# Convolution tail of the scan kernel: the eight-step Pool batches re-cut into a pipeline that finishes one batch late, with new counts for the closing Vector batch and the output stores

A Trainium2 kernel in raw Bass, reviewed for correctness before it was run.

## The reference

~~~python
import numpy as np
import jax
import jax.numpy as jnp
def _softmax(x, axis=-1):
    return jax.nn.softmax(x, axis=axis)
def _gelu(x):
    return jax.nn.gelu(x, approximate=True)
def _silu(x):
    return jax.nn.silu(x)
def _sigmoid(x):
    return jax.nn.sigmoid(x)
def _layernorm(x, axis=-1, eps=1e-05):
    m = jnp.mean(x, axis=axis, keepdims=True)
    v = jnp.var(x, axis=axis, keepdims=True)
    return (x - m) / jnp.sqrt(v + eps)
def _scatter_add(tgt, idx, src, axis=0):
    return tgt.at[idx].add(src)
def _segment_sum(src, seg, n):
    return jax.ops.segment_sum(src, seg, n)
kernel_name = 'mk_cond_resid_d4_seqx_r4_20ee24'
def setup_inputs(seed: int=0):
    np.random.seed(seed)
    _w = jnp.asarray
    def _rec_inputs():
        import jax
        import jax.numpy as jnp
        _rk = jax.random.key(seed)
        x = -0.0003929 + 0.9999 * jax.random.normal(jax.random.fold_in(_rk, 1), (4, 512, 512), jnp.float32)
        _lenS = 512 - jax.random.randint(jax.random.fold_in(_rk, 7), (4,), 0, max(1, 512 // 4) + 1, jnp.int32)
        _lenS2 = 512 - jax.random.randint(jax.random.fold_in(_rk, 8), (4,), 0, max(1, 512 // 4) + 1, jnp.int32)
        cond_2048 = 0.00782532 + 1.00527 * jax.random.normal(jax.random.fold_in(_rk, 11), (4, 512), jnp.float32)
        return (x, cond_2048)
    x, cond_2048 = _rec_inputs()
    def _L0_cond_setup():
        import jax, jax.numpy as jnp
        import numpy as np
        HEADS = 16
        EPS = 1e-06
        def _rms_norm(x, g):
            xf = x.astype(jnp.float32)
            y = xf * jax.lax.rsqrt(jnp.mean(xf * xf, axis=-1, keepdims=True) + EPS)
            return y.astype(x.dtype) * g
        key = jax.random.key(seed)
        ks = jax.random.split(key, 6)
        b, n, dim, emb_dim = (4, 512, 512, 512)
        d_head = dim // HEADS
        return {'x': jax.random.normal(ks[0], (b, n, dim), jnp.float32), 'emb': jax.random.normal(ks[1], (b, 1, emb_dim), jnp.float32), 'W_emb': jax.random.normal(ks[2], (emb_dim, 2 * dim), jnp.float32) * emb_dim ** (-0.5), 'b_emb': jnp.zeros((2 * dim,), jnp.float32), 'g_norm': jnp.ones((dim,), jnp.float32), 'W_qkv': jax.random.normal(ks[3], (dim, 3 * dim), jnp.float32) * dim ** (-0.5), 'g_q': jnp.ones((d_head,), jnp.float32), 'g_k': jnp.ones((d_head,), jnp.float32), 'W_out': jax.random.normal(ks[4], (dim, dim), jnp.float32) * dim ** (-0.5)}
    _L0_cond_all = _L0_cond_setup()
    _L0_cond_in = {k: v for k, v in _L0_cond_all.items() if k in ('W_emb', 'b_emb', 'g_norm', 'W_qkv', 'g_q', 'g_k', 'W_out')}
    del _L0_cond_all
    def _L1_cond_setup():
        import jax, jax.numpy as jnp
        import numpy as np
        B, T, D = (16, 128, 512)
        key = jax.random.key(seed)
        k0, k1, k2, k3 = jax.random.split(key, 4)
        scale = 1.0 / np.sqrt(D)
        return {'initial_state': jax.random.normal(k0, (B, D), jnp.float32), 'inputs': jax.random.normal(k1, (B, T, D), jnp.float32), 'W_ih': jax.random.normal(k2, (D, 3 * D), jnp.float32) * scale, 'W_hh': jax.random.normal(k3, (D, 3 * D), jnp.float32) * scale, 'b_ih': jnp.zeros((3 * D,), jnp.float32), 'b_hh': jnp.zeros((3 * D,), jnp.float32)}
    _L1_cond_all = _L1_cond_setup()
    _L1_cond_in = {k: v for k, v in _L1_cond_all.items() if k in ('W_ih', 'W_hh', 'b_ih', 'b_hh')}
    del _L1_cond_all
    def _L2_cond_setup():
        import jax, jax.numpy as jnp
        import numpy as np
        key = jax.random.key(seed)
        k1, k2 = jax.random.split(key)
        B, T, C, K = (4, 1024, 512, 4)
        x = jax.random.normal(k1, (B, T, C), dtype=jnp.float32)
        w = jax.random.normal(k2, (K, 1, C), dtype=jnp.float32) * 0.1
        return {'x': x, 'w': w}
    _L2_cond_all = _L2_cond_setup()
    _L2_cond_in = {k: v for k, v in _L2_cond_all.items() if k in ()}
    del _L2_cond_all
    def _L3_cond_setup():
        import jax, jax.numpy as jnp
        import numpy as np
        key = jax.random.key(seed)
        k1, k2, k3 = jax.random.split(key, 3)
        B, L, D, K = (4, 1024, 512, 4)
        x = jax.random.normal(k1, (B, L, D), dtype=jnp.float32)
        w = jax.random.normal(k2, (K, 1, D), dtype=jnp.float32) * 0.1
        b = jax.random.normal(k3, (D,), dtype=jnp.float32) * 0.1
        return {'x': x, 'w': w, 'b': b}
    _L3_cond_all = _L3_cond_setup()
    _L3_cond_in = {k: v for k, v in _L3_cond_all.items() if k in ('b',)}
    del _L3_cond_all
    return {'x': x, 'cond_2048': cond_2048, 'L0_cond_W_emb': _L0_cond_in['W_emb'], 'L0_cond_b_emb': _L0_cond_in['b_emb'], 'L0_cond_g_norm': _L0_cond_in['g_norm'], 'L0_cond_W_qkv': _L0_cond_in['W_qkv'], 'L0_cond_g_q': _L0_cond_in['g_q'], 'L0_cond_g_k': _L0_cond_in['g_k'], 'L0_cond_W_out': _L0_cond_in['W_out'], 'L1_cond_W_ih': _L1_cond_in['W_ih'], 'L1_cond_W_hh': _L1_cond_in['W_hh'], 'L1_cond_b_ih': _L1_cond_in['b_ih'], 'L1_cond_b_hh': _L1_cond_in['b_hh'], 'L3_cond_b': _L3_cond_in['b']}
def reference(x, cond_2048, L0_cond_W_emb, L0_cond_b_emb, L0_cond_g_norm, L0_cond_W_qkv, L0_cond_g_q, L0_cond_g_k, L0_cond_W_out, L1_cond_W_ih, L1_cond_W_hh, L1_cond_b_ih, L1_cond_b_hh, L3_cond_b):
    import jax
    import jax.numpy as jnp
    def _L0_cond_ref(x, emb, W_emb, b_emb, g_norm, W_qkv, g_q, g_k, W_out):
        import jax, jax.numpy as jnp
        import numpy as np
        HEADS = 16
        EPS = 1e-06
        def _rms_norm(x, g):
            xf = x.astype(jnp.float32)
            y = xf * jax.lax.rsqrt(jnp.mean(xf * xf, axis=-1, keepdims=True) + EPS)
            return y.astype(x.dtype) * g
        b, n, dim = x.shape
        h = HEADS
        d = dim // h
        scale_shift = emb @ W_emb + b_emb
        scale, shift = jnp.split(scale_shift, 2, axis=-1)
        xn = _rms_norm(x, g_norm) * (1.0 + scale) + shift
        qkv = xn @ W_qkv
        qkv = qkv.reshape(b, n, 3, h, d)
        q, k, v = jnp.moveaxis(qkv, 2, 0)
        q = jnp.swapaxes(q, 1, 2)
        k = jnp.swapaxes(k, 1, 2)
        v = jnp.swapaxes(v, 1, 2)
        q = _rms_norm(q, g_q)
        k = _rms_norm(k, g_k)
        logits = jnp.einsum('bhqd,bhkd->bhqk', q, k) * d ** (-0.5)
        attn = jax.nn.softmax(logits, axis=-1)
        o = jnp.einsum('bhqk,bhkd->bhqd', attn, v)
        o = jnp.swapaxes(o, 1, 2).reshape(b, n, dim)
        return o + o @ W_out
    def _L1_cond_ref(initial_state, inputs, W_ih, W_hh, b_ih, b_hh):
        import jax, jax.numpy as jnp
        import numpy as np
        B, T, D = (16, 128, 512)
        def cell(h, x):
            gi = x @ W_ih + b_ih
            gh = h @ W_hh + b_hh
            i_r, i_z, i_n = jnp.split(gi, 3, axis=-1)
            h_r, h_z, h_n = jnp.split(gh, 3, axis=-1)
            r = jax.nn.sigmoid(i_r + h_r)
            z = jax.nn.sigmoid(i_z + h_z)
            n = jnp.tanh(i_n + r * h_n)
            h_new = (1.0 - z) * n + z * h
            return (h_new, h_new)
        xs = jnp.swapaxes(inputs, 0, 1)
        _, hs = jax.lax.scan(cell, initial_state, xs)
        return jnp.swapaxes(hs, 0, 1)
    def _L2_cond_ref(x, w):
        import jax, jax.numpy as jnp
        import numpy as np
        K = w.shape[0]
        C = x.shape[-1]
        y = jax.lax.conv_general_dilated(x, w, window_strides=(1,), padding=[(K - 1, 0)], dimension_numbers=('NHC', 'HIO', 'NHC'), feature_group_count=C)
        return y
    def _L3_cond_ref(x, w, b):
        import jax, jax.numpy as jnp
        import numpy as np
        K = w.shape[0]
        D = x.shape[-1]
        y = jax.lax.conv_general_dilated(x, w, window_strides=(1,), padding=[(K - 1, 0)], feature_group_count=D, dimension_numbers=('NWC', 'WIO', 'NWC'))
        return y + b
    x = x + _L0_cond_ref(x, cond_2048[:, None, :], L0_cond_W_emb, L0_cond_b_emb, L0_cond_g_norm, L0_cond_W_qkv, L0_cond_g_q, L0_cond_g_k, L0_cond_W_out)
    x = x + _L1_cond_ref(cond_2048, x, L1_cond_W_ih, L1_cond_W_hh, L1_cond_b_ih, L1_cond_b_hh)
    x = x + _L2_cond_ref(x, cond_2048[:, None, :])
    x = x + _L3_cond_ref(x, cond_2048[:, None, :], L3_cond_b)
    return x
_drawn_inputs = setup_inputs
def setup_inputs(seed=0):
    import zlib
    import numpy as np
    out = dict(_drawn_inputs(seed))
    spreads = {'L0_cond_b_emb': (0.0, 0.1),
     'L0_cond_g_norm': (1.0, 0.2),
     'L0_cond_g_q': (1.0, 0.6),
     'L0_cond_g_k': (1.0, 0.6),
     'L1_cond_b_ih': (0.0, 0.329),
     'L1_cond_b_hh': (0.0, 0.53)}
    factors = {'L3_cond_b': 8.0}
    for name, (base, spread) in spreads.items():
        noise = np.random.default_rng([zlib.crc32(name.encode()), seed]).standard_normal(out[name].shape)
        drawn = base * np.exp(spread * noise) if base else spread * noise
        out[name] = jnp.asarray(drawn.astype(out[name].dtype))
    for name, factor in factors.items():
        out[name] = (out[name] * factor).astype(out[name].dtype)
    return out
~~~

## The kernel before

This version passed the check below.

Parts that the change does not touch are left out, as marked.

~~~python
import math
import concourse.bass as bass
from concourse import mybir
from contextlib import ExitStack
F32 = mybir.dt.float32
BF16 = mybir.dt.bfloat16
ALU = mybir.AluOpType
ACT = mybir.ActivationFunctionType
AX = mybir.AxisListType
B, T, D, HEADS = 4, 512, 512, 16
P = 128
C = D // P
NG = 4
DH = D // HEADS
TAPS = B
PAD = TAPS - 1
TP = T + PAD
TB = T // P
NI = C * B
EPS = 1e-6
NS = C * B
R_COND, R_GN, R_B3, R_BES, R_BEH, R_BN, R_GQ, R_GK, NR = 0, 4, 5, 6, 7, 8, 9, 10, 11
def build(nc, x, vec, w_emb, w_qk, w_v, w_out, w_rz, w_n, w_hh, b_rz, out):
    with ExitStack() as ctx:
        def sb(name, shape, dt=F32):
            return ctx.enter_context(nc.sbuf_tensor(name, shape, dt))
        def sem(name):
            return ctx.enter_context(nc.semaphore(name))
        ps = ctx.enter_context(nc.psum_tensor("ps", [P, 8 * 512], F32))
# ... lines 30 to 34 left out
        arena = sb("arena", [P, 36608])
        def at(first, n):
            return arena[:, first:first + n]
        used = [0]
# ... lines 39 to 55 left out
        NPT = 3
# ... lines 57 to 78 left out
        PQ, PK, SS, OB = 4, 5, 6, 7
# ... lines 80 to 100 left out
        SLOT, RING, HALF = 384, 16, 8
        ring = at(19456, RING * SLOT).rearrange("p (s n) -> p s n", s=RING)
        gi_d = nc.dram_tensor("gi_d", (T // 32, B, 32, 2 * NG, P), F32).ap()
# ... lines 104 to 108 left out
        UNIT = (("n", 0), ("n", 1), (0, 0), (0, 1), ("n", 2), (1, 0), (1, 1), ("n", 3), (2, 0), (2, 1))
        FINAL, LAST_N = (PQ, PK, 0, 1), (SS, OB, PQ, PK)
        def broadcast(v):
            return v.rearrange("(a n) -> a n", a=1).broadcast_to([P, v.shape[0]])
        def gate_of(c):
            return gi_n.rearrange("p (h b c) t -> p h c b t", h=2, c=2)[:, c // 2, c % 2]
        def load_ring(e, half, first, batches=B):
            slots = slice(HALF * half, HALF * half + HALF)
            for g in range(NG):
# ... lines 118 to 129 left out
        NH = NI // 2
        HS = 3 * NH
# ... lines 132 to 143 left out
        RN, RZ, FA, FN = (0, 1), (2, 3), 4, 5
        N_CLEAR = 8
# ... lines 146 to 162 left out
        with nc.Block() as block:
            @block.sync
            def _(e):
                for c in range(0, 2):
                    e.dma_start(seq_cb[:, c, 0, PAD:TP], x[:, c, 0, :]).then_inc(l_x0[c], 16)
                e.dma_start(vecT[:].rearrange("p c r -> p (c r)"), vec).then_inc(l_vec, 16)
                e.wait_ge(l_emb[1], 16)
# ... lines 170 to 172 left out
                for c in range(2, C):
                    e.dma_start(wqk[:, c].rearrange("p s k n -> p (s k n)"), w_qk[:, c, :]).then_inc(l_qk[c], 16)
                e.dma_start(seq_cb[:, :, 1, PAD:TP], x[:, :, 1, :]).then_inc(l_x[0], 16)
                e.dma_start(wout.rearrange("p k n -> p (k n)"), w_out).then_inc(l_out, 16)
                for b in range(2, B):
                    e.dma_start(seq_cb[:, :, b, PAD:TP], x[:, :, b, :]).then_inc(l_x[b - 1], 16)
                e.dma_start(whh[:].rearrange("p k n -> p (k n)"), w_hh).then_inc(s_whh, 16)
                e.wait_ge(p_v, TB * B)
# ... lines 181 to 205 left out
            def _(e):
                def wait(sem_, n):
                    e.wait_ge(sem_, n)
                    e.sem_inc(s_apart, 1)
                def add_shift(b):
                    for c in range(C):
                        wait(d_xn, C * b + c + 1)
                        e.tensor_scalar(xnT[:, c], xnT[:, c], modT[:, 1, c, b:b + 1], 0.0, ALU.add, ALU.add
                                        ).then_inc(g_xn, 1)
                def add_first(n):
                    wait(a_exp, 8 * n + 4)
                    if n:
                        wait(p_sum, n)
                    e.tensor_tensor(acc, pT[:, (4 * n) % NPT], pT[:, (4 * n + 1) % NPT], ALU.add).then_inc(g_acc, 1)
                def add_third(n):
                    wait(g_acc, 3 * n + 1)
                    wait(a_exp, 8 * n + 6)
                    e.tensor_tensor(acc, acc, pT[:, (4 * n + 2) % NPT], ALU.add).then_inc(g_acc, 1)
                def add_last(n):
                    wait(g_acc, 3 * n + 2)
                    wait(a_exp, 8 * n + 8)
                    e.tensor_tensor(acc, acc, pT[:, (4 * n + 3) % NPT], ALU.add).then_inc(g_acc, 1)
                e.memset(ident[:], 0.0).then_inc(g_const, 1)
                wait(g_const, 1)
                e.affine_select(out=ident[:], in_=ident[:], compare_op=ALU.not_equal, fill=1.0, base=0,
                                pattern=[[-1, P]], channel_multiplier=1).then_inc(g_const, 1)
                e.memset(seq[:, :, 0:PAD], 0.0).then_inc(g_const, 1)
                for n in range(NS):
                    add_first(n)
# ... lines 235 to 240 left out
            def _(e):
                def squares_x(b):
# ... lines 243 to 245 left out
                    for c in range(C):
                        if b == 0:
                            e.wait_ge(l_x0[c], 16)
                        e.activation(xsq[:, c], seq_cb[:, c, b, PAD:TP], ACT.Square).then_inc(a_xsq, 1)
                def rms_x(b):
                    e.wait_ge(p_xs, C * b + C)
# ... lines 252 to 295 left out
                for c in range(2, C):
                    e.dma_start(seq_cb[:, c, 0, PAD:TP], x[:, c, 0, :]).then_inc(l_x0[c], 16)
                for k in range(C):
                    e.dma_start(wemb[:, k].rearrange("p q G n -> p (q G n)"), w_emb[:, 2 * D * k:2 * D * k + 2 * D]
# ... lines 300 to 355 left out
            def _(e):
# ... lines 357 to 399 left out
                def take(u):
# ... lines 401 to 405 left out
                    else:
                        if b == 2 and q == 0:
                            e.wait_ge(g_store[0], P // 32 * 16)
                        part = slice(D * q, D * q + D)
                        e.tensor_tensor(stg[b][:, part], bank[PQ + u % 2], bias_rz[:, part], ALU.add).then_inc(g_take, 1)
                def sum_biases():
                    e.wait_ge(g_bias, 32)
                    e.tensor_tensor(bias_rz, bias_rz, bias_hh, ALU.add).then_inc(g_sum, 1)
                    e.wait_ge(g_sum, 1)
                k = d_const
# ... lines 416 to 436 left out
                e.scalar_tensor_tensor(modT[:, 0], modT[:, 0], 1.0, vecT[:, :, R_GN:R_GN + 1].broadcast_to([P, C, B]),
                                       ALU.add, ALU.mult).then_inc(d_mod, 1)
                e.wait_ge(d_mod, 3)
                scale_x(0)
# ... lines 441 to 450 left out
                for c in range(C):
                    d = wout[:, c, P * c:P * c + P]
                    e.tensor_tensor(d, d, ident[:], ALU.add).then_inc(d_wout, 1)
                for c in range(C):
                    items = slice(B * c, B * c + B)
# ... lines 456 to 510 left out
                for q in range(2):
                    part = slice(D * q, D * q + D)
                    e.wait_ge(g_last, q + 1)
                    e.tensor_tensor(stg[B - 1][:, part], bank[2 + q], bias_rz[:, part], ALU.add).then_inc(g_take, 1)
            @block.tensor
            def _(e):
                def product(dst, w, v, start, stop):
                    for g in range(NG):
                        rows = slice(32 * g, 32 * g + 32)
# ... lines 520 to 555 left out
                def norm(s, n):
# ... lines 557 to 562 left out
                    elif n == 1:
                        e.wait_ge(a_ln[1], 1)
                    else:
                        e.wait_ge(a_rx, 1)
                    e.wait_ge(a_sq[s], n + 1)
                    product(bank[SS], onesb[:], sqb[:, s], True, True).then_inc(p_norm[s], 1)
                def value_tile(n, i, chunks):
                    b, t = v_of(n, i)
                    for k in chunks:
                        if k == 0:
                            if b == 0 and t == 0:
                                e.wait_ge(l_v, 16)
                            if n == -1:
                                e.wait_ge(a_v, i + 1)
                            else:
                                e.wait_ge(a_sq[i], max(n + 3, 2))
                        last = product(bank[PQ + i], xnT[:, k, P * t:P * t + P], wv[:, k], k == 0, k == C - 1)
                        if k == C - 1:
                            last.then_inc(p_v, 1)
                def out_tile(n, i, chunks):
                    b, c = out_of(n, i)
                    for k in chunks:
                        if k == 0:
# ... lines 586 to 589 left out
                            if n + 2 < NS:
                                e.wait_ge(a_sq[i], n + 3)
                            else:
                                free(e, 13 if n == NS else n - 1, i, 0)
                        last = product(bank[PQ + i], wout[:, k, P * c:P * c + P], oT[:, b % 2, k], k == 0, k == C - 1)
                        if k == C - 1:
# ... lines 596 to 601 left out
                def scores(n, j):
# ... lines 603 to 609 left out
                    for g in range(NG):
                        q = slice(32 * g, 32 * g + 32)
                        last = e.matmul(bank[g], qT[q, n % 3, P * j:P * j + P], kT[q, n % 3], start=True, stop=True)
                    last.then_inc(p_s, 1)
                def gates(first, last):
                    rows = slice(PAD, PAD + P)
                    for p in range(first, last):
                        u, k = divmod(p, C)
                        b, q = UNIT[u]
# ... lines 619 to 625 left out
                        if b == "n":
                            done = product(bank[PQ + u % 2][:, 0:3 * P], wn[:, k, P * q:P * q + P], seq[:, B * k:B * k + 3, rows],
                                           k == 0, k == C - 1)
                        else:
                            done = product(bank[PQ + u % 2], seq[:, B * k + b, rows], wrz[:, k, D * q:D * q + D],
                                           k == 0, k == C - 1)
                        if k == C - 1:
                            done.then_inc(g_unit, 1)
                def out_last(c, chunks):
                    for k in chunks:
# ... lines 636 to 639 left out
                        if k == C - 1:
                            e.wait_ge(d_o, NS)
                        done = product(bank[FINAL[c]], wout[:, k, P * c:P * c + P], oT[:, (B - 1) % 2, k], k == 0, k == C - 1)
                    if C - 1 in chunks:
                        done.then_inc(p_out, 1)
                def gates_last():
                    rows = slice(PAD, PAD + P)
                    for q in range(2):
                        for k in range(C):
                            if q == 0:
                                e.wait_ge(d_out, C * (B - 1) + k + 1)
                            done = product(bank[2 + q], seq[:, B * k + B - 1, rows], wrz[:, k, D * q:D * q + D], k == 0, k == C - 1)
                        done.then_inc(g_last, 1)
                    for c in range(C):
                        for k in range(C):
                            done = product(bank[LAST_N[c]][:, 0:P], wn[:, k, P * c:P * c + P], seq[:, B * k + B - 1, rows],
                                           k == 0, k == C - 1)
                        done.then_inc(g_n, 1)
                def turn_tops(n):
                    if n + 1 < NS:
                        e.wait_ge(a_ln[1], n + 2)
                    else:
                        e.wait_ge(a_lsum, n - 1)
                    e.wait_ge(d_top, n + 1)
                    for t in range(TB):
                        last = product(bank[SS][:, P * t:P * t + P], top_h[:, t], ident_h[:], True, True)
                    last.then_inc(p_top, 1)
                def shifted(n, j):
# ... lines 668 to 671 left out
                    for g in range(NG):
                        if g % 2 == 0 and n + 1 < NS:
                            e.wait_ge(d_max, 8 * (n + 1) + 2 * j + g // 2 + 1)
                        q = slice(32 * g, 32 * g + 32)
                        e.matmul(bank[g], kT[q, n % 3, P * j:P * j + P], qT[q, n % 3], start=True, stop=False)
                    for g in range(NG):
                        q = slice(32 * g, 32 * g + 32)
                        last = e.matmul(bank[g], ones_h[q, :], mT[q, :], start=False, stop=True)
                        if g % 2:
                            last.then_inc(p_st, 1)
# ... lines 682 to 695 left out
                def sums(n):
                    e.wait_ge(a_top, min(n + 2, NS))
                    if has_x(n + 1):
                        e.wait_ge(a_rx, 2 * ((n + 1) // 4 + 1) + 1)
                    e.wait_ge(g_acc, 3 * n + (3 if n + 1 < NS else 2))
                    terms = [acc] if n + 1 < NS else [acc, pT[:, (4 * n + 3) % NPT]]
                    for i, src in enumerate(terms):
                        for g in range(NG):
                            last = e.matmul(bank[SS][32 * g:32 * g + 32], ones[:, 0:32], src[:, g], start=i == 0,
                                            stop=i + 1 == len(terms))
                    last.then_inc(p_sum, 1)
# ... lines 707 to 775 left out
                        gates(5 * j - 2, 5 * j)
                    shifted(n, j)
                    gates(5 * j, 5 * j + 3)
                turn_tops(n + 1)
                n = NS - 1
                for j in range(4):
                    if j:
                        gates(16 + 5 * j, 19 + 5 * j)
                    weigh_late(n, j)
                    shifted(n, j)
                    if j < 3:
                        gates(19 + 5 * j - (j == 0), 21 + 5 * j)
                gates(34, C * len(UNIT))
                weigh(n, 2)
                weigh(n, 3)
                sums(n)
                for c in (2, 3, 0, 1):
                    out_last(c, range(C - 1))
                for c in range(C):
                    out_last(c, range(C - 1, C))
                gates_last()
        AW, NW = 114, 55
        CW = 2 * NW
        RZ_AT = [min(AW * j, 2 * D - AW) for j in range(-(-2 * D // AW))]
        N_AT = [min(a, T - NW) for a in range(P, T, NW)]
        RZ_BLOCKS = [(g, first) for g in range(P // 32, T // 32) for first in RZ_AT]
        N_BLOCKS = [(first, c, b) for first in N_AT for c in range(C) for b in (0, 2)]
        BODIES = 2 * len(N_BLOCKS)
        NRZ = len(RZ_BLOCKS)
        assert NRZ <= BODIES and 4 * BODIES <= T
        blk = tile([P, 2, AW])
        used[0] = 7168
        a_fixed = tile([P, C, P])
        a_moving = tile([P, C, AW])
        n_fixed = tile([P, 2, P])
        n_moving = tile([P, 2, CW])
        NB, POOL_OPS, END_OPS = 8, 7, 13
        wide = NB * NI
        s_store, s_end = sem("out_store"), sem("s_end")
        def conv_part(i):
            return prd[:, wide * i:wide * i + wide].rearrange("p (i s) -> p i s", s=NB)
        def along(v):
            return v.rearrange("p (i s) -> p i s", s=1).broadcast_to([P, NI, NB])
        def conv_product(e, src, k, t):
            return e.tensor_tensor(conv_part(k), along(tap[:, k]), src[:, :, bass.ds(t + k, NB)], ALU.mult)
        def conv_halves(e):
            return e.tensor_tensor(prd[:, 4 * wide:6 * wide], prd[:, 0:2 * wide], prd[:, 2 * wide:4 * wide], ALU.add)
        stores = [(P * i, P, 4 * j, 4) for i in range(TB - 1) for j in range(4)]
        stores += [(T - P, 64, 0, NI), (T - 64, 32, 0, NI), (T - 32, 32, 0, NI)]
        def store(e, first, n, item, items):
            if first + n < T:
                e.wait_ge(st["s_pool"], POOL_OPS * ((first + n) // NB))
            else:
                e.wait_ge(s_end, END_OPS)
            e.dma_start(out[:, item:item + items, first:first + n], seq[:, item:item + items, first:first + n]).then_inc(s_store, 16)
        with nc.Block() as block:
            @block.sync
            def _(e):
                def bring_rz(q, v):
                    if q >= NRZ:
                        e.sem_inc(s_apair[v], 32)
                        return
                    g, first = RZ_BLOCKS[q]
                    ks = slice(2 * v, 2 * v + 2)
                    if first == 0:
                        e.dma_start(a_fixed[:, ks, :].rearrange("p k (b t) -> p (k b) t", b=B),
                                    seq[:, 2 * B * v:2 * B * v + 2 * B, PAD + 32 * g:PAD + 32 * g + 32]).then_inc(s_apair[v], 16)
                    else:
                        e.sem_inc(s_apair[v], 16)
                    e.dma_start(a_moving[:, ks, :], wrz[:, ks, first:first + AW]).then_inc(s_apair[v], 16)
                def bring_n(r):
                    first, c, b = N_BLOCKS[r // 2]
                    e.dma_start(n_fixed, wn[:, 2 * (r % 2):2 * (r % 2) + 2, P * c:P * c + P]).then_inc(st["s_npair"], 16)
                    for i in range(2):
                        e.dma_start(n_moving[:, i].rearrange("p (b t) -> p b t", b=2),
                                    seq_cb[:, 2 * (r % 2) + i, b:b + 2, PAD + first:PAD + first + NW]).then_inc(st["s_npair"], 16)
                def keep(q):
                    e.wait_ge(st["s_ataken"], q + 2)
                    g, first = RZ_BLOCKS[q]
                    skip = RZ_AT[-2] + AW - first if first == RZ_AT[-1] else 0
                    rows = gi_d[g].rearrange("b t j n -> (b t) (j n)")
                    e.dma_start(rows[:, first + skip:first + AW], blk[:, q % 2, skip:AW]).then_inc(s_kept[q % 2], 16)
                def next_half(first):
                    if first % 32 == 0 and first >= P:
                        done = len(RZ_AT) * (first // 32 - P // 32 + 1)
                        for i in range(2):
                            e.wait_ge(s_kept[i], 16 * (1 + (done + 1 - i) // 2))
                    e.wait_ge(st["s_seed_z"], 2 * (first - HALF))
                    load_ring(e, first // HALF % 2, first)
                for i in range(2):
                    e.sem_inc(s_kept[i], 16)
# ... lines 867 to 894 left out
            def _(e):
                def step(t, u):
                    def count(v):
                        return v if isinstance(v, int) else e.snap(v)
                    half = (count(2 * t + 1), count(2 * t + 2))
                    h4 = count(2 * t + 4)
                    now = count(t + PAD)
                    def turn_rn(h):
                        e.wait_ge(st["s_rn"], half[h])
# ... lines 904 to 911 left out
                    def scan_n(h):
                        e.wait_ge(st["s_sig"], half[h])
                        e.tensor_tensor_scan(pre[:, h], r_d0[:, h], trn[:, h, 1, 0:2 * NH], 0.0,
                                             ALU.mult, ALU.add).then_inc(st["s_pre"], 1)
                    def scan_h(h):
                        e.wait_ge(st["s_tanh"], half[h])
                        e.tensor_tensor_scan(hb[:, 1 - u, h, 0:HS], z_d0[:, h], hb[:, u, h, 1:HS + 1], 0.0,
                                             ALU.mult, ALU.add).then_inc(st["s_h"], 1)
                    turn_rn(0)
                    turn_z(0)
# ... lines 922 to 927 left out
                    e.wait_ge(st["s_h"], h4)
                    x_now = seq[:, :, bass.ds(now, 1)].rearrange("p (h c b) t -> p h c (b t)", h=2, c=2)
                    e.tensor_tensor(x_now, x_now,
                                    hb[:, 1 - u, :, 0:HS].rearrange("p h (b c s) -> p h c b s", c=2, s=3)[:, :, :, :, 2],
                                    ALU.add).then_inc(st["s_x3"], 1)
                def take_rz(q):
                    e.wait_ge(st["s_rzpart"], 2 * q + 2)
                    if q >= NRZ:
                        e.sem_inc(st["s_ataken"], 1)
                        return
                    first = RZ_BLOCKS[q][1]
                    e.wait_ge(s_kept[q % 2], 16 * (1 + q // 2))
                    e.tensor_tensor(blk[:, q % 2], bank[FA][:, 0:AW], bias_rz[:, first:first + AW], ALU.add
                                    ).then_inc(st["s_ataken"], 1)
                def seed_n(r):
                    if r:
                        e.wait_ge(st["s_nfree"], r)
                    c = N_BLOCKS[r][1]
                    e.tensor_copy(bank[FN][:, 0:CW], vecT[:, c, R_BN:R_BN + 1].broadcast_to([P, CW])).then_inc(st["s_nseed"], 2)
                def take_n(r):
                    first, c, b = N_BLOCKS[r]
                    e.wait_ge(st["s_npart"], 2 * r + 2)
                    e.tensor_copy(gate_of(c)[:, b:b + 2, first:first + NW], bank[FN][:, 0:CW].rearrange("p (b t) -> p b t", b=2)
                                  ).then_inc(st["s_nfree"], 1)
                e.wait_ge(st["s_clear"], N_CLEAR)
                e.sem_inc(st["s_h"], 2)
                e.sem_inc(st["s_ataken"], 1)
                seed_n(0)
                for q in range(BODIES):
                    for v in range(4):
                        step(4 * q + v, v % 2)
                        if v == 0 and q and q % 2 == 0:
                            seed_n(q // 2)
                        if v == 2:
                            take_rz(q)
                        if v == 3 and q % 2 == 1:
                            take_n(q // 2)
                with e.Fori(2 * BODIES, T // 2) as it:
                    for v in range(2):
                        step(it * 2 + v, v)
                t, done = T - NB, s_end
                e.wait_ge(st["s_pool"], POOL_OPS * (T // NB - 1))
                e.wait_ge(st["s_x3"], T)
                for k in range(TAPS):
                    conv_product(e, seq, k, t).then_inc(done, 1)
                e.wait_ge(done, 4)
                conv_halves(e).then_inc(done, 1)
                e.wait_ge(done, 5)
                e.tensor_tensor(seq2[:, :, t + PAD:T + PAD], conv_part(4), conv_part(5), ALU.add).then_inc(done, 1)
                e.wait_ge(done, 6)
                for k in range(TAPS):
                    conv_product(e, seq2, k, t).then_inc(done, 1)
                e.wait_ge(done, 10)
                conv_halves(e).then_inc(done, 1)
                e.wait_ge(done, 11)
                e.tensor_tensor(conv_part(6), conv_part(4), conv_part(5), ALU.add).then_inc(done, 1)
                e.wait_ge(done, 12)
                e.tensor_tensor(seq[:, :, t:T], conv_part(6), along(b3x[:]), ALU.add).then_inc(done, 1)
            @block.scalar
            def _(e):
                e.wait_ge(st["s_clear"], N_CLEAR)
                n_in = trn[:, :, 1, 0:2 * NH].rearrange("p h (i s) -> p h i s", s=2)[:, :, :, 1]
                def bring(t):
                    e.activation(n_in, gi_n[:, :, bass.ds(t, 1)].rearrange("p (h i) a -> p h (i a)", h=2), ACT.Copy)
                def seed_rn(h, s):
                    e.activation(bank[RN[h]][:, 0:P].rearrange("p (q n) -> p q n", q=2),
                                 at(19456 + SLOT * s + 64 * h, 512).rearrange("p (q w) -> p q w", q=2)[:, :, 0:64], ACT.Copy).then_inc(st["s_seed_rn"], 1)
                def seed_z(h, s):
                    e.activation(bank[RZ[h]][:, 0:64], ring[:, s, P + 64 * h:P + 64 * h + 64], ACT.Copy
                                 ).then_inc(st["s_seed_z"], 1)
                e.wait_ge(s_ring[0], 16 * NG)
                e.wait_ge(s_first, 16 * NG)
                for h in range(2):
                    seed_rn(h, 0)
                for h in range(2):
                    seed_z(h, 0)
                bring(0)
                with e.Fori(0, T // RING) as it:
                    for v in range(RING):
                        u = v % 2
                        t = it * RING + v
                        s = (v + 1) % RING
                        half = (e.snap(2 * t + 1), e.snap(2 * t + 2))
                        turned = [e.snap(4 * t + i) for i in (1, 2, 3, 4)]
                        following = e.snap(t + 1)
                        def reset(h):
                            e.wait_ge(st["s_tr"], turned[2 * h])
                            e.activation(r_d0[:, h].rearrange("p (i s) -> p i s", s=2)[:, :, 1],
                                         trn[:, h, 0, 0:2 * NH].rearrange("p (i s) -> p i s", s=2)[:, :, 0],
                                         ACT.Sigmoid).then_inc(st["s_sig"], 1)
                        def update(h):
                            e.wait_ge(st["s_tr"], turned[2 * h + 1])
                            e.activation(z_d0[:, h].rearrange("p (i s) -> p i s", s=3)[:, :, 2], trz[:, h, 0:NH],
                                         ACT.Sigmoid)
# ... lines 1022 to 1026 left out
                        if s % HALF == 0:
                            e.wait_ge(s_ring[s // HALF], (it + (1 if s else 2)) * (16 * NG))
                        reset(0)
                        seed_rn(0, s)
# ... lines 1031 to 1040 left out
            def _(e):
                wv = whh[:].rearrange("p c (q G n) -> p c q G n", q=3, G=NG)
                def step(t, u):
                    half = (e.snap(2 * t + 1), e.snap(2 * t + 2))
                    def products(dst, gates, h, k2):
                        n = len(range(3)[gates]) * 64
                        for k in (2 * k2, 2 * k2 + 1):
                            hv = h_of(u, k // 2).rearrange("p (b c) -> p b c", c=2)[:, :, k % 2]
                            for G in range(NG):
                                last = e.matmul(bank[dst[h]][32 * G:32 * G + B, 0:n], hv,
                                                wv[:, k, gates, G, 64 * h:64 * h + 64],
                                                start=False, stop=k2 == 1 and k == C - 1, skip_group_check=True)
                        return last
                    rn, z = slice(0, 3, 2), slice(1, 2)
                    e.wait_ge(st["s_h"], half[0])
# ... lines 1056 to 1068 left out
                def part_rz(v, q):
                    if v == 0:
                        e.wait_ge(st["s_ataken"], e.snap(q + 1))
                    e.wait_ge(s_apair[v], e.snap(q * 32 + 32))
                    for k in (2 * v, 2 * v + 1):
                        for g in range(NG):
                            rows = slice(32 * g, 32 * g + 32)
                            last = e.matmul(bank[FA][rows, 0:AW], a_fixed[:, k, rows], a_moving[:, k, :],
                                            start=k == 0, stop=k == C - 1)
                    last.then_inc(st["s_rzpart"], 1)
                def part_n(q):
                    e.wait_ge(st["s_nseed"], e.snap(q + 1))
                    e.wait_ge(st["s_npair"], e.snap(q * 48 + 48))
                    for k in range(2):
                        for g in range(NG):
                            rows = slice(32 * g, 32 * g + 32)
                            last = e.matmul(bank[FN][rows, 0:CW], n_fixed[:, k, rows], n_moving[:, k, :],
                                            start=False, stop=k == 1, skip_group_check=True)
                    last.then_inc(st["s_npart"], 1)
                e.wait_ge(st["s_clear"], N_CLEAR)
                with e.Fori(0, BODIES) as it:
                    for v in range(4):
                        step(it * 4 + v, v % 2)
                        if v < 2:
                            part_rz(v, it)
                        elif v == 2:
                            part_n(it)
                with e.Fori(2 * BODIES, T // 2) as it:
                    for v in range(2):
                        step(it * 2 + v, v)
            @block.gpsimd
            def _(e):
                e.wait_ge(st["s_clear"], N_CLEAR)
                s = st["s_pool"]
                def wait(sem_, n):
                    e.wait_ge(sem_, n)
                    e.sem_inc(s_apart, 1)
                with e.Fori(0, T // NB - 1) as it:
                    t = e.snap(it * NB)
                    def let_in(m):
                        wait(st["s_x3"], it * NB + NB + m)
                    let_in(0)
                    conv_product(e, seq, 0, t)
                    conv_product(e, seq, 1, t)
                    let_in(1)
                    conv_product(e, seq, 2, t)
                    conv_product(e, seq, 3, t).then_inc(s, 1)
                    let_in(2)
                    wait(s, it * POOL_OPS + 1)
                    conv_halves(e).then_inc(s, 1)
                    let_in(3)
                    wait(s, it * POOL_OPS + 2)
                    e.tensor_tensor(seq2[:, :, bass.ds(it * NB + PAD, NB)], conv_part(4), conv_part(5), ALU.add).then_inc(s, 1)
                    wait(s, it * POOL_OPS + 3)
                    conv_product(e, seq2, 0, t)
                    let_in(4)
                    conv_product(e, seq2, 1, t)
                    conv_product(e, seq2, 2, t)
                    let_in(5)
                    conv_product(e, seq2, 3, t).then_inc(s, 1)
                    let_in(6)
                    wait(s, it * POOL_OPS + 4)
                    conv_halves(e).then_inc(s, 1)
                    let_in(7)
                    wait(s, it * POOL_OPS + 5)
                    e.tensor_tensor(conv_part(6), conv_part(4), conv_part(5), ALU.add).then_inc(s, 1)
                    wait(s, it * POOL_OPS + 6)
                    e.tensor_tensor(seq[:, :, bass.ds(t, NB)], conv_part(6), along(b3x[:]), ALU.add).then_inc(s, 1)
                    wait(s, it * POOL_OPS + 7)
_INS = ['x', 'cond_2048', 'L0_cond_W_emb', 'L0_cond_b_emb', 'L0_cond_g_norm', 'L0_cond_W_qkv', 'L0_cond_g_q',
        'L0_cond_g_k', 'L0_cond_W_out', 'L1_cond_W_ih', 'L1_cond_W_hh', 'L1_cond_b_ih', 'L1_cond_b_hh', 'L3_cond_b']
def kernel(**inputs):
    import numpy as np
    import concourse.bacc as bacc
    from concourse.bass_utils import run_bass_kernel_spmd
    x, cond, W_emb, b_emb, g_norm, W_qkv, g_q, g_k, W_out, W_ih, W_hh, b_ih, b_hh, b3 = [np.asarray(inputs[n]) for n in _INS]
    def rows(w):
        return w.reshape(C, P, -1).transpose(1, 0, 2)
    def by_group(w):
        return w.reshape(-1, w.shape[-1] // D, C, NG, DH).transpose(0, 1, 3, 2, 4).reshape(w.shape)
    def rz_blocks(w):
        return by_group(w).reshape(-1, 2, NG, P).transpose(0, 2, 1, 3).reshape(w.shape)
    def by_feature(v):
        return v.reshape(C, P).T
    def by_head(g):
        return np.broadcast_to(np.tile(g, NG)[:, None], (P, C))
    columns = [by_feature(cond[b]) for b in range(B)] + [by_feature(g_norm), by_feature(b3)]
    columns += [by_feature(b_emb[0:D]), by_feature(b_emb[D:2 * D]), by_feature(b_ih[2 * D:3 * D])]
    columns += [by_head(g_q), by_head(g_k)]
    qk = rows(W_qkv[:, 0:2 * D]).reshape(P, C, 2, C, P).transpose(0, 3, 2, 1, 4)
    laid = {
        "x": x.transpose(2, 0, 1).reshape(C, P, B, T).transpose(1, 0, 2, 3),
        "vec": np.stack(columns, axis=2).reshape(P, C * NR),
        "w_emb": rows(by_group(W_emb)).reshape(P, -1),
        "w_qk": qk.reshape(P, C, -1),
        "w_v": rows(W_qkv[:, 2 * D:3 * D]).reshape(P, -1),
        "w_out": rows(W_out).reshape(P, -1),
        "w_rz": rows(rz_blocks(W_ih[:, 0:2 * D])).reshape(P, -1),
        "w_n": rows(W_ih[:, 2 * D:3 * D]).reshape(P, -1),
        "w_hh": rows(by_group(W_hh)).reshape(P, -1),
        "b_rz": np.concatenate([rz_blocks(b_ih[None, 0:2 * D]), rz_blocks(b_hh[None, 0:2 * D]), by_group(b_hh[None, 2 * D:3 * D])],
                               axis=1)[0],
    }
    nc = bacc.Bacc("TRN2", target_bir_lowering=False, num_devices=1)
    arrays, args = {}, []
    for name, a in laid.items():
        a = np.ascontiguousarray(a)
        arrays[f"in_{name}"] = a
        args.append(nc.dram_tensor(f"in_{name}", a.shape, mybir.dt.from_np(a.dtype), kind="ExternalInput").ap())
    args.append(nc.dram_tensor("out_0", (P, NI, T), F32, kind="ExternalOutput").ap())
    build(nc, *args)
    r = run_bass_kernel_spmd(nc, [arrays], core_ids=[0])
    return r.results[0]["out_0"].reshape(P, C, B, T).transpose(2, 3, 1, 0).reshape(B, T, D)
~~~

## The change

The Pool engine runs the two causal convolutions over eight time steps at a time beside the GRU scan. The change splits each batch into eight counted stages spread over the eight scan steps, and leaves the last two additions of a batch to the start of the next one, so that Pool works evenly and does not wait at the batch end. The Vector engine's closing batch now starts as soon as the part of `seq2` that it needs is written, while Pool completes its own last batch. The stores wait for the new counts of both engines.

~~~diff
--- before.py
+++ after.py
@@ -808,26 +808,27 @@
         a_fixed = tile([P, C, P])
         a_moving = tile([P, C, AW])
         n_fixed = tile([P, 2, P])
         n_moving = tile([P, 2, CW])
-        NB, POOL_OPS, END_OPS = 8, 7, 13
+        NB, POOL_OPS, END_OPS = 8, 8, 15
         wide = NB * NI
         s_store, s_end = sem("out_store"), sem("s_end")
         def conv_part(i):
             return prd[:, wide * i:wide * i + wide].rearrange("p (i s) -> p i s", s=NB)
         def along(v):
             return v.rearrange("p (i s) -> p i s", s=1).broadcast_to([P, NI, NB])
         def conv_product(e, src, k, t):
             return e.tensor_tensor(conv_part(k), along(tap[:, k]), src[:, :, bass.ds(t + k, NB)], ALU.mult)
-        def conv_halves(e):
-            return e.tensor_tensor(prd[:, 4 * wide:6 * wide], prd[:, 0:2 * wide], prd[:, 2 * wide:4 * wide], ALU.add)
+        def conv_add(e, dst, a, b):
+            return e.tensor_tensor(conv_part(dst), conv_part(a), conv_part(b), ALU.add)
         stores = [(P * i, P, 4 * j, 4) for i in range(TB - 1) for j in range(4)]
         stores += [(T - P, 64, 0, NI), (T - 64, 32, 0, NI), (T - 32, 32, 0, NI)]
         def store(e, first, n, item, items):
             if first + n < T:
-                e.wait_ge(st["s_pool"], POOL_OPS * ((first + n) // NB))
+                e.wait_ge(st["s_pool"], POOL_OPS * ((first + n) // NB) + 2)
             else:
                 e.wait_ge(s_end, END_OPS)
+                e.wait_ge(st["s_pool"], POOL_OPS * (T // NB - 1) + 2)
             e.dma_start(out[:, item:item + items, first:first + n], seq[:, item:item + items, first:first + n]).then_inc(s_store, 16)
         with nc.Block() as block:
             @block.sync
             def _(e):
@@ -965,25 +966,26 @@
                 with e.Fori(2 * BODIES, T // 2) as it:
                     for v in range(2):
                         step(it * 2 + v, v)
                 t, done = T - NB, s_end
-                e.wait_ge(st["s_pool"], POOL_OPS * (T // NB - 1))
+                e.wait_ge(st["s_pool"], POOL_OPS * (T // NB - 2) + 5)
                 e.wait_ge(st["s_x3"], T)
-                for k in range(TAPS):
-                    conv_product(e, seq, k, t).then_inc(done, 1)
-                e.wait_ge(done, 4)
-                conv_halves(e).then_inc(done, 1)
-                e.wait_ge(done, 5)
-                e.tensor_tensor(seq2[:, :, t + PAD:T + PAD], conv_part(4), conv_part(5), ALU.add).then_inc(done, 1)
-                e.wait_ge(done, 6)
-                for k in range(TAPS):
-                    conv_product(e, seq2, k, t).then_inc(done, 1)
-                e.wait_ge(done, 10)
-                conv_halves(e).then_inc(done, 1)
-                e.wait_ge(done, 11)
-                e.tensor_tensor(conv_part(6), conv_part(4), conv_part(5), ALU.add).then_inc(done, 1)
-                e.wait_ge(done, 12)
-                e.tensor_tensor(seq[:, :, t:T], conv_part(6), along(b3x[:]), ALU.add).then_inc(done, 1)
+                for src in (seq, seq2):
+                    n = 0 if src is seq else 7
+                    for k in range(TAPS):
+                        conv_product(e, src, k, t).then_inc(done, 1)
+                    e.wait_ge(done, n + 2)
+                    conv_add(e, 4, 0, 1).then_inc(done, 1)
+                    e.wait_ge(done, n + 4)
+                    conv_add(e, 5, 2, 3).then_inc(done, 1)
+                    e.wait_ge(done, n + 6)
+                    if src is seq:
+                        e.tensor_tensor(seq2[:, :, t + PAD:T + PAD], conv_part(4), conv_part(5), ALU.add).then_inc(done, 1)
+                        e.wait_ge(done, n + 7)
+                    else:
+                        conv_add(e, 4, 4, 5).then_inc(done, 1)
+                        e.wait_ge(done, n + 7)
+                        e.tensor_tensor(seq[:, :, t:T], conv_part(4), along(b3x[:]), ALU.add).then_inc(done, 1)
             @block.scalar
             def _(e):
                 e.wait_ge(st["s_clear"], N_CLEAR)
                 n_in = trn[:, :, 1, 0:2 * NH].rearrange("p h (i s) -> p h i s", s=2)[:, :, :, 1]
@@ -1102,40 +1104,56 @@
                 s = st["s_pool"]
                 def wait(sem_, n):
                     e.wait_ge(sem_, n)
                     e.sem_inc(s_apart, 1)
-                with e.Fori(0, T // NB - 1) as it:
-                    t = e.snap(it * NB)
+                def batch(it, t, finish):
                     def let_in(m):
                         wait(st["s_x3"], it * NB + NB + m)
+                    def made(n):
+                        wait(s, it * POOL_OPS + n)
                     let_in(0)
-                    conv_product(e, seq, 0, t)
-                    conv_product(e, seq, 1, t)
+                    if finish:
+                        made(0)
+                        conv_add(e, 6, 6, 7)
+                    conv_product(e, seq, 0, t).then_inc(s, 1)
                     let_in(1)
+                    if finish:
+                        made(1)
+                        e.tensor_tensor(seq[:, :, bass.ds(t - NB, NB)], conv_part(6), conv_part(3), ALU.add)
+                    conv_product(e, seq, 1, t).then_inc(s, 1)
+                    let_in(2)
+                    made(2)
                     conv_product(e, seq, 2, t)
                     conv_product(e, seq, 3, t).then_inc(s, 1)
-                    let_in(2)
-                    wait(s, it * POOL_OPS + 1)
-                    conv_halves(e).then_inc(s, 1)
                     let_in(3)
-                    wait(s, it * POOL_OPS + 2)
-                    e.tensor_tensor(seq2[:, :, bass.ds(it * NB + PAD, NB)], conv_part(4), conv_part(5), ALU.add).then_inc(s, 1)
-                    wait(s, it * POOL_OPS + 3)
+                    made(3)
+                    conv_add(e, 4, 0, 1)
+                    conv_add(e, 5, 2, 3).then_inc(s, 1)
+                    let_in(4)
+                    made(4)
+                    e.tensor_tensor(seq2[:, :, bass.ds(t + PAD, NB)], conv_part(4), conv_part(5), ALU.add).then_inc(s, 1)
+                    let_in(5)
+                    made(5)
                     conv_product(e, seq2, 0, t)
-                    let_in(4)
-                    conv_product(e, seq2, 1, t)
+                    conv_product(e, seq2, 1, t).then_inc(s, 1)
+                    let_in(6)
+                    made(6)
                     conv_product(e, seq2, 2, t)
-                    let_in(5)
-                    conv_product(e, seq2, 3, t).then_inc(s, 1)
-                    let_in(6)
-                    wait(s, it * POOL_OPS + 4)
-                    conv_halves(e).then_inc(s, 1)
+                    e.tensor_tensor(conv_part(6), conv_part(0), along(b3x[:]), ALU.add).then_inc(s, 1)
                     let_in(7)
-                    wait(s, it * POOL_OPS + 5)
-                    e.tensor_tensor(conv_part(6), conv_part(4), conv_part(5), ALU.add).then_inc(s, 1)
-                    wait(s, it * POOL_OPS + 6)
-                    e.tensor_tensor(seq[:, :, bass.ds(t, NB)], conv_part(6), along(b3x[:]), ALU.add).then_inc(s, 1)
-                    wait(s, it * POOL_OPS + 7)
+                    made(7)
+                    conv_product(e, seq2, 3, t)
+                    conv_add(e, 7, 1, 2).then_inc(s, 1)
+                batch(0, 0, False)
+                with e.Fori(1, T // NB - 1) as it:
+                    batch(it, e.snap(it * NB), True)
+                n = POOL_OPS * (T // NB - 1)
+                wait(st["s_x3"], T)
+                wait(s, n)
+                conv_add(e, 6, 6, 7).then_inc(s, 1)
+                wait(s, n + 1)
+                e.tensor_tensor(seq[:, :, T - 2 * NB:T - NB], conv_part(6), conv_part(3), ALU.add).then_inc(s, 1)
+                wait(s, n + 2)
 _INS = ['x', 'cond_2048', 'L0_cond_W_emb', 'L0_cond_b_emb', 'L0_cond_g_norm', 'L0_cond_W_qkv', 'L0_cond_g_q',
         'L0_cond_g_k', 'L0_cond_W_out', 'L1_cond_W_ih', 'L1_cond_W_hh', 'L1_cond_b_ih', 'L1_cond_b_hh', 'L3_cond_b']
 def kernel(**inputs):
     import numpy as np
~~~

## The check

The check is the build for the chip, then a run in the instruction-level simulator with its race detector on. The run must end, and the outputs must be finite and agree with the reference within bounds. The ways it can end:

A. it passes
B. a data race: two accesses to the same memory (SBUF, PSUM or DRAM) that nothing orders, a PSUM bank conflict among them
C. a semaphore race: a wait that different increments can meet, or an increment or clear that is not ordered with a wait and can change what the wait sees
D. deadlock or hang: instructions wait on each other for ever, whether the build finds the cycle, the simulator stops, or the run times out
E. NaN or inf turns up in an output or on the way
F. wrong values: finite, but they differ from the reference by more than the check allows
G. a read of memory that was never written or still holds another tile's data, or an access out of bounds
H. the build refuses the kernel: no space, an operand or instruction that the hardware rules do not allow, or a check of the builder such as low-precision accumulation
I. the chip stops the program with an error

## The review, before the run

**Pool, one batch.** `POOL_OPS` is 8, and the increments per trip are: product 0, product 1, products 2+3, adds 4+5, the `seq2` write, `seq2` products 0+1, product 2 with part 6, product 3 with part 7. That makes eight. The reuse of scratch inside Pool holds:
- Part 6 is rewritten at stage 7, after its reader at stage 2.
- Part 3 is overwritten at stage 3 under `made(2)`, after the late `conv_part(6), conv_part(3)` sum.
- Part 7 is read under `made(0)`, which waits for the whole previous batch.
- Parts 0 and 1 are rewritten under `made(5)`, after stage 4 read them.

Uncounted instructions are covered by a later counted one on the same engine, as the old products were.

**Input and columns.** `let_in(0)` waits for `it * NB + NB`, so all eight steps are in `seq` before any product. The delayed write covers columns `t-8..t-1`, and the batch reads from `t` on. `batch(0, 0, False)` skips the finish, and the loop from 1 keeps `t - NB` at 0 or more.

**Stores.** Columns below `8m` are finished at stage 2 of batch `m`, which is `POOL_OPS * m + 2` and matches. For the last store, Pool ends at 504 + 2 = 506 and Vector at 7 + 8 = 15 = `END_OPS`. Both are waited for. Some store call sites are not shown, and a store now needs Pool about two scan steps later. A ring load queued behind such a store could in principle block it, but nothing shown suggests that.

**Vector tail, own order.** The waits n+2, n+4, n+6 and n+7 with n = 0 and 7 match its increments. Part 4 is rewritten in the second pass only after the `seq2` write was counted.

**Vector tail against Pool: `seq` and `seq2`.** The new wait is `POOL_OPS * (T // NB - 2) + 5` = 8·62 + 5 = 501, the `seq2` write of Pool's batch 62. Vector reads `seq2` from column 504, and batch 62 wrote 499..506, so this is enough. Vector's write of `seq` 504..511 follows batch 62's reads of `seq` (count 499). Pool's last `seq` write is 496..503, disjoint.

**Vector tail against Pool: `prd`.** This is the place that deserves the least trust. `conv_part(i)` returns a slice of the one `prd`, whichever engine calls it. After 501 Pool still has to:
- write parts 0 and 1 (count 502);
- write part 2 and read part 0 (503);
- write part 3 and read parts 1 and 2 (504);
- read part 3 in the closing `conv_part(6), conv_part(3)` sum (506).

Vector, released at 501, runs `conv_product(e, src, k, t)` into parts 0..3. Its other wait, `s_x3` at T, counts its own increments and says nothing of Pool. Pool's last `let_in` needs 511, and its closing code also waits for `s_x3` at T = 512. Both engines are therefore released by the same event. Pool does one add and then reads part 3, while Vector overwrites parts 0, 1, 2 and 3 in turn.

No Pool semaphore between 502 and 506 is waited for by Vector before these writes. The old wait, `POOL_OPS * (T // NB - 1)`, covered all of Pool's work. The new one protects `seq2` and forgets the shared scratch. Parts 4 and 5 are safe, since Pool last read them at stage 5. If the detector missed the overlap, times 493..500 minus padding effects, that is output columns 496..503, could come out wrong.

**Other doubts.** `conv_part(7)` needs `prd` to hold 8·128 = 1024 columns. Its declaration is not shown, and the old code needed only 896. All scratch cells are written before they are read. The regrouped fp32 sums are harmless.

Chances: A 4%, B 84%, C 1%, D 2%, E 0.5%, F 3%, G 1.5%, H 3.5%, I 0.5%.

Forecast: B.

## The result

The version failed with a data race.

~~~text
RaceCondition: Single-core race (core 0)
WRITE(arena) without proper synchronization with prior op READ(arena) which is Pool instruction #1008, but this WRITE is only synchronized with Pool instructions through #1004.
Prior Instruction I-17077 :  PL TensorTensor out=[dt.float32@arena_set+35460:[[36608, 128], [1, 128]]] in=[dt.float32@arena_set+34692:[[36608, 128], [1, 128]], dt.float32@b3x_set:[[16, 128], [1, 16], [0, 8]]] op=AluOpType.add  update:S[s_pool]++1
Current Instruction I-15684 : DVE TensorTensor wait:S[s_x3]>=512 out=[dt.float32@arena_set+34692:[[36608, 128], [1, 128]]] in=[dt.float32@tap_set:[[64, 128], [1, 16], [0, 8]], dt.float32@seq_set+504:[[8240, 128], [515, 16], [1, 8]]] op=AluOpType.mult  update:S[s_end]++1
~~~

## The repair

A later version passed the same check. Against the failing version:

~~~diff
--- before.py
+++ after.py
@@ -806,26 +806,27 @@
         blk = tile([P, 2, AW])
         used[0] = 7168
         a_fixed = tile([P, C, P])
         a_moving = tile([P, C, AW])
         n_fixed = tile([P, 2, P])
         n_moving = tile([P, 2, CW])
         NB, POOL_OPS, END_OPS = 8, 8, 15
         wide = NB * NI
         s_store, s_end = sem("out_store"), sem("s_end")
-        def conv_part(i):
-            return prd[:, wide * i:wide * i + wide].rearrange("p (i s) -> p i s", s=NB)
+        ended = at(6144, 6 * wide)
+        def conv_part(i, held=prd):
+            return held[:, wide * i:wide * i + wide].rearrange("p (i s) -> p i s", s=NB)
         def along(v):
             return v.rearrange("p (i s) -> p i s", s=1).broadcast_to([P, NI, NB])
-        def conv_product(e, src, k, t):
-            return e.tensor_tensor(conv_part(k), along(tap[:, k]), src[:, :, bass.ds(t + k, NB)], ALU.mult)
-        def conv_add(e, dst, a, b):
-            return e.tensor_tensor(conv_part(dst), conv_part(a), conv_part(b), ALU.add)
+        def conv_product(e, src, k, t, held=prd):
+            return e.tensor_tensor(conv_part(k, held), along(tap[:, k]), src[:, :, bass.ds(t + k, NB)], ALU.mult)
+        def conv_add(e, dst, a, b, held=prd):
+            return e.tensor_tensor(conv_part(dst, held), conv_part(a, held), conv_part(b, held), ALU.add)
         stores = [(P * i, P, 4 * j, 4) for i in range(TB - 1) for j in range(4)]
         stores += [(T - P, 64, 0, NI), (T - 64, 32, 0, NI), (T - 32, 32, 0, NI)]
         def store(e, first, n, item, items):
             if first + n < T:
                 e.wait_ge(st["s_pool"], POOL_OPS * ((first + n) // NB) + 2)
             else:
                 e.wait_ge(s_end, END_OPS)
                 e.wait_ge(st["s_pool"], POOL_OPS * (T // NB - 1) + 2)
             e.dma_start(out[:, item:item + items, first:first + n], seq[:, item:item + items, first:first + n]).then_inc(s_store, 16)
@@ -966,31 +967,31 @@
                 with e.Fori(2 * BODIES, T // 2) as it:
                     for v in range(2):
                         step(it * 2 + v, v)
                 t, done = T - NB, s_end
                 e.wait_ge(st["s_pool"], POOL_OPS * (T // NB - 2) + 5)
                 e.wait_ge(st["s_x3"], T)
                 for src in (seq, seq2):
                     n = 0 if src is seq else 7
                     for k in range(TAPS):
-                        conv_product(e, src, k, t).then_inc(done, 1)
+                        conv_product(e, src, k, t, ended).then_inc(done, 1)
                     e.wait_ge(done, n + 2)
-                    conv_add(e, 4, 0, 1).then_inc(done, 1)
+                    conv_add(e, 4, 0, 1, ended).then_inc(done, 1)
                     e.wait_ge(done, n + 4)
-                    conv_add(e, 5, 2, 3).then_inc(done, 1)
+                    conv_add(e, 5, 2, 3, ended).then_inc(done, 1)
                     e.wait_ge(done, n + 6)
                     if src is seq:
-                        e.tensor_tensor(seq2[:, :, t + PAD:T + PAD], conv_part(4), conv_part(5), ALU.add).then_inc(done, 1)
+                        e.tensor_tensor(seq2[:, :, t + PAD:T + PAD], conv_part(4, ended), conv_part(5, ended), ALU.add).then_inc(done, 1)
                         e.wait_ge(done, n + 7)
                     else:
-                        conv_add(e, 4, 4, 5).then_inc(done, 1)
+                        conv_add(e, 4, 4, 5, ended).then_inc(done, 1)
                         e.wait_ge(done, n + 7)
-                        e.tensor_tensor(seq[:, :, t:T], conv_part(4), along(b3x[:]), ALU.add).then_inc(done, 1)
+                        e.tensor_tensor(seq[:, :, t:T], conv_part(4, ended), along(b3x[:]), ALU.add).then_inc(done, 1)
             @block.scalar
             def _(e):
                 e.wait_ge(st["s_clear"], N_CLEAR)
                 n_in = trn[:, :, 1, 0:2 * NH].rearrange("p h (i s) -> p h i s", s=2)[:, :, :, 1]
                 def bring(t):
                     e.activation(n_in, gi_n[:, :, bass.ds(t, 1)].rearrange("p (h i) a -> p h (i a)", h=2), ACT.Copy)
                 def seed_rn(h, s):
                     e.activation(bank[RN[h]][:, 0:P].rearrange("p (q n) -> p q n", q=2),
                                  at(19456 + SLOT * s + 64 * h, 512).rearrange("p (q w) -> p q w", q=2)[:, :, 0:64], ACT.Copy).then_inc(st["s_seed_rn"], 1)
~~~

## Which parts matter

Each of these was run through the same check:

- only the part of the repair at lines 815 to 822 (from `def conv_part(i):`) of the failing version: failed with a data race, as before

## Why

**The fault.** The scratch `prd` serves two engines. `conv_part(i)` returns a slice of it whoever calls, so Pool's batches and Vector's closing batch use the same parts 0 to 5. `wide` is 8·16 = 128, and the message puts part 0 at arena column 34692 and part 6 at 34692 + 6·128 = 35460.

The old Vector wait, `POOL_OPS * (T // NB - 1)` with seven counts a batch, came to 441, the end of Pool's 63 batches. The change replaces it with `e.wait_ge(st["s_pool"], POOL_OPS * (T // NB - 2) + 5)`, which is 8·62 + 5 = 501. Batch b ends on count 8b + 8, so 501 is the fifth count of batch 62, its `seq2` write. That covers the `seq2` columns Vector needs and not the scratch.

After count 501 Pool still has to:
- write parts 0 and 1 (502);
- write part 2 and read part 0 (503);
- write part 3 and read parts 1 and 2 (504);
- read part 3 in the closing `conv_part(6), conv_part(3)` sum (506).

Vector's next wait, `e.wait_ge(st["s_x3"], T)`, counts Vector's own increments. It then runs `conv_product(e, src, k, t).then_inc(done, 1)` into parts 0 to 3.

**The message.** It says the write "is only synchronized with Pool instructions through #1004". That is the `seq2` write which count 501 proves. The next four Pool tensor instructions are `seq2` products 0, 1 and 2, then `e.tensor_tensor(conv_part(6), conv_part(0), along(b3x[:]), ALU.add)`. The last is #1008, reading 34692 and writing 35460. The current instruction writes 34692, reads `seq` from column 504 and carries `S[s_x3]>=512`, so it is Vector's first closing product. The pair is a Pool read of part 0 and a Vector write of part 0.

**The repair.** It adds `ended = at(6144, 6 * wide)`, 768 columns, and passes `ended` to every Vector product, sum and part of the closing batch. Pool keeps `prd`. No wait changes: 501 is enough once `seq` and `seq2` are the only shared operands that either engine still writes.

On those two, Vector writes `seq2` 507..514 while Pool reads up to 506. Vector writes `seq` 504..511, and Pool's last `seq` write is 496..503. The overlap is gone, so this is a cure and not a silencing of the check.

The run of the part at lines 815 to 822 shows that the definitions alone are not enough. It defines `ended` and the `held=prd` default, but Vector's calls still take the default, and the race stays. The calls that pass `ended` move the addresses, and they need the definitions. Parts 4 and 5 were not in conflict, because Pool last read them at count 501. They moved along with the rest.

Another repair is to keep `prd` and have Vector wait for `POOL_OPS * (T // NB - 1) + 2` = 506. This is not run, and it gives up the overlap the change wanted.

**Not settled.** The message names one pair. The write of part 0 at 502 and the accesses to parts 1 to 3 are equally unordered by the printed code. What columns 6144 to 6911 held earlier is in lines left out; the passing run is the evidence that they are free by then.

## On a chip

Harm is possible on a chip: if Pool lags, Vector's products can overwrite parts 0 to 3 before Pool reads them, or Pool's late writes can replace Vector's, giving wrong output in columns 496 to 511. This rests on the code and on the Trainium skill, "Trainium Architecture — The Big Picture", by which engines run in parallel and synchronize only through semaphores; whether real timing would hit the overlap was not run.

## The review in hindsight

The review named the fault and chose the right letter. The deciding step was to list what Pool still does after 501 and set it against the parts Vector writes. Its line "write part 2 and read part 0 (503)" contains the very read the tool reported. The step that asked what the old wait had protected, "protects `seq2` and forgets the shared scratch", gave the cause.

Two details are loose. "Both engines are therefore released by the same event" holds only for Pool's closing code, which waits for `s_x3` at T. The flagged read stands behind `let_in(6)`, which is 496 + 8 + 6 = 510, so Pool may start it two scan steps before Vector's tail. It is unordered, but not started by the same event.

The phrase "times 493..500 minus padding effects" is muddled. Batch 62 delivers output columns 496..503, which are also the times.

The doubt about the size of `prd` for part 7 is closed by the later version, which still uses that part on Pool and passes.

## What to carry to other kernels

When a wait is lowered so that one engine may start earlier, list everything the old wait ordered, scratch included, and not only the data the new count is named after. Count what the other engine still reads and writes after the new value, and compare those addresses with everything the waiting engine reads and writes from there on, until a later wait orders the two. A helper that hides a fixed buffer can make two engines share it silently; if each is given its own region, check that the region is free by then and that the calls use it, since adding the parameter with the old default left this race in place.
